# A change to a kernel

A Trainium2 kernel in Tile. Each change is traced through the code before it is run; then its result is given, and at the end why.

## The inputs

From the reference program:

~~~python
kernel_name = 'mk_gnn_resnorm_d2_gnn_r8_6564ee'
_drawn_inputs = setup_inputs
def setup_inputs(seed: int=0):
    np.random.seed(seed)
    _w = jnp.asarray
    def _rec_inputs():
        import jax
        import jax.numpy as jnp
        _gk = jax.random.key(seed)
        x = -0.000202 + 1 * jax.random.normal(jax.random.fold_in(_gk, 1), (12500, 256), jnp.float32)
        src = jax.random.randint(jax.random.fold_in(_gk, 2), (200000,), 0, 12500, jnp.int32)
        dst = jax.random.randint(jax.random.fold_in(_gk, 3), (200000,), 0, 12500, jnp.int32)
        _o = jnp.argsort(dst, stable=True)
        src = src[_o]
        dst = dst[_o]
        return (x, src, dst)
    x, src, dst = _rec_inputs()
    def _L0_gnn_setup():
        import jax, jax.numpy as jnp
        import numpy as np
        N_NODES = 3125
        N_EDGES = 50000
        D = 256
        key = jax.random.key(seed)
        k1, k2, k3, k4, k5 = jax.random.split(key, 5)
        feat = jax.random.normal(k1, (N_NODES, D), dtype=jnp.float32)
        src = jax.random.randint(k2, (N_EDGES,), 0, N_NODES, dtype=jnp.int32)
        dst = jax.random.randint(k3, (N_EDGES,), 0, N_NODES, dtype=jnp.int32)
        a = float(np.sqrt(6.0 / (D + D)))
        W1 = jax.random.uniform(k4, (D, D), minval=-a, maxval=a, dtype=jnp.float32)
        W2 = jax.random.uniform(k5, (D, D), minval=-a, maxval=a, dtype=jnp.float32)
        b = jnp.zeros((D,), dtype=jnp.float32)
        return {'feat': feat, 'W1': W1, 'W2': W2, 'b': b, 'src': src, 'dst': dst}
    _L0_gnn_all = _L0_gnn_setup()
    _L0_gnn_in = {k: v for k, v in _L0_gnn_all.items() if k in ('W1', 'W2', 'b')}
    del _L0_gnn_all
    def _L1_gnn_setup():
        import jax, jax.numpy as jnp
        import numpy as np
        N_NODES = 12500
        N_EDGES = 200000
        IN_DIM = 256
        OUT_DIM = 256
        key = jax.random.key(seed)
        k1, k2, k3 = jax.random.split(key, 3)
        x = jax.random.normal(k1, (N_NODES, IN_DIM), dtype=jnp.float32)
        limit = 0.1 * np.sqrt(6.0 / (IN_DIM + OUT_DIM))
        W = jax.random.uniform(k2, (OUT_DIM, IN_DIM), dtype=jnp.float32, minval=-limit, maxval=limit)
        b = jnp.zeros((OUT_DIM,), dtype=jnp.float32)
        edge_index = jax.random.randint(k3, (2, N_EDGES), 0, N_NODES, dtype=jnp.int64)
        return {'x': x, 'W': W, 'b': b, 'edge_index': edge_index}
    _L1_gnn_all = _L1_gnn_setup()
    _L1_gnn_in = {k: v for k, v in _L1_gnn_all.items() if k in ('W', 'b')}
    del _L1_gnn_all
    return {'x': x, 'src': src, 'dst': dst, 'L0_gnn_W1': _L0_gnn_in['W1'], 'L0_gnn_W2': _L0_gnn_in['W2'], 'L0_gnn_b': _L0_gnn_in['b'], 'L1_gnn_W': _L1_gnn_in['W'], 'L1_gnn_b': _L1_gnn_in['b']}
def setup_inputs(seed=0):
    import zlib
    import numpy as np
    out = dict(_drawn_inputs(seed))
    spreads = {'L0_gnn_b': (0.0, 0.8), 'L1_gnn_b': (0.0, 0.1)}
    factors = {'L0_gnn_W2': 3.893}
    for name, (base, spread) in spreads.items():
        noise = np.random.default_rng([zlib.crc32(name.encode()), seed]).standard_normal(out[name].shape)
        drawn = base * np.exp(spread * noise) if base else spread * noise
        out[name] = jnp.asarray(drawn.astype(out[name].dtype))
    for name, factor in factors.items():
        out[name] = (out[name] * factor).astype(out[name].dtype)
    return out
~~~

## The kernel

This version passes the check below. Parts that the changes do not touch are left out, as marked.

~~~python
from contextlib import ExitStack
import numpy as np
import concourse.bass as bass
import concourse.tile as tile
from concourse import mybir
from concourse._compat import with_exitstack
F32 = mybir.dt.float32
F16 = mybir.dt.float16
I32 = mybir.dt.int32
ALU = mybir.AluOpType
AF = mybir.ActivationFunctionType
AX = mybir.AxisListType
PS = bass.MemoryType.PSUM
DR = bass.MemoryType.DRAM
N = 12500
E = 200000
D = 256
P = 128
NT = (N + P - 1) // P
NPAD = NT * P
NCH = (E + P - 1) // P
NQ = (NCH + P - 1) // P
LOSC = 2048.0
BIG = 3.6e9
ECH = 125
EIT = E // ECH
HC = 100
SB = 5
NSA = 22
SMP = 32
DBG = {}
PTAB = (1, 4)
VTAB = ()
SEG = 4
NPIECE = 8
NBUILD = 11
LEAD = 5
DV1 = 0.12
DV2 = 0.45
ZSIG = 5.0
NP1 = 56
NP2 = 48
KS = 68
GB = 4
GU = 2
LAU = 5
WGRP = 0.6
WBUILD = 0.35
WBUILD0 = 0.8
WEXP = 0.3
SH1 = 0.0
SH2 = 0.0
PB = 4
PC = 18
PCAP = PC * P
NG = 25
NS = 32 * NT
def rows_of(t):
    return min(P, N - t * P)
def seg_windows():
    nn = SEG * P
# ... lines 62 to 67 left out
    for k in range(KS):
        e0, e1 = k * P, (k + 1) * P - 1
        lo = int(np.searchsorted(up[1:], e0, side="right"))
        hi = int(np.searchsorted(dn[:nn], e1, side="right")) - 1
        lo = max(0, min(lo, nn - 1))
        hi = max(lo, min(hi, nn - 1))
        win.append((lo // 32, hi // 32))
    return win
WIN = seg_windows()
MW = 32 * max(b - a + 1 for a, b in WIN)
FIRST, LAST = {}, {}
# ... lines 79 to 108 left out
def gnn_kernel(ctx, tc, x, src, dst, W1, W2, b0, W, b1, c_16, c_32, c_sel, c_tri, out):
    nc = tc.nc
    V, A, T_, G_ = nc.vector, nc.scalar, nc.tensor, nc.gpsimd
    cp = ctx.enter_context(tc.tile_pool(name="const", bufs=1))
    dp = ctx.enter_context(tc.tile_pool(name="dram", bufs=1, space=DR))
    tab1 = dp.tile([N, 2 * D], F16, name="tab1")
    tab2 = dp.tile([N, 2 * D], F16, name="tab2")
    x1d = dp.tile([N, D], F32, name="x1d")
    k16 = cp.tile([P, sum(w for _, w in C16)], F16, name="k16")
    nc.sync.dma_start(k16, c_16)
    k32 = cp.tile([P, sum(w for _, w in C32)], F32, name="k32")
# ... lines 120 to 133 left out
    ones = cp.tile([P, 1], F32, name="ones")
    V.memset(ones, 1.0)
    ones16 = cp.tile([P, 1], F16, name="ones16")
    V.memset(ones16, 1.0)
    w1s = cp.tile([P, 2, D], F32, name="w1s")
    w2s = cp.tile([P, 2, D], F32, name="w2s")
    wts = cp.tile([P, 2, D], F32, name="wts")
    b0s = cp.tile([P, D], F32, name="b0s")
    b1s = cp.tile([P, D], F32, name="b1s")
    NSEG = NP1 // SEG
    NPE = NT - NP2
    NPBT = (NPE + PB - 1) // PB
    srcI = cp.tile([P, NSEG * KS], I32, name="srcI")
    drelP = cp.tile([P, NSEG * KS, 2], F16, name="drelP")
    dslP = cp.tile([P, NPE, NG, 2], F16, name="dslP")
    ovS = cp.tile([P, NPBT], I32, name="ovS")
    ovD = cp.tile([P, NPBT, 2], F16, name="ovD")
    ssl = dp.tile([NPE, NT, 32], F16, name="ssl")
    starts = cp.tile([1, NT + NSEG], I32, name="starts")
    r = cp.tile([P, NT], F32, name="r")
    r2k = cp.tile([P, NT], F32, name="r2k")
    rlo = cp.tile([P, NT], F32, name="rlo")
    mask = cp.tile([P, NT], F32, name="mask")
    deg = cp.tile([P, NT], F32, name="deg")
    V.memset(deg, 0.0)
    rdeg = cp.tile([P, NT], F32, name="rdeg")
    bfac = cp.tile([P, NT], F32, name="bfac")
    eps = cp.tile([P, 1], F32, name="eps")
    V.memset(eps, 1e-5)
    mxs = cp.tile([P, NT], F32, name="mxs")
    V.memset(mxs, 0.0)
    bad = cp.tile([1, 1], I32, name="bad")
    TG = 7
    Tt = [cp.tile([P, min(TG, NT - t0), 2 * D], F16, name=f"T{t0}") for t0 in range(0, NT, TG)]
    V.memset(Tt[-1][64:, (NT - 1) % TG], 0.0)
    def trow(b):
        return Tt[b // TG][:, b % TG]
    def pairs(ap, g, h):
        return ap[:, :, None, :].to_broadcast([P, g, h, 2])
    def iot(ap, g, h):
        return ap.rearrange("p (h t) -> p h t", t=2)[:, None].to_broadcast([P, g, h, 2])
    def halves(ap):
        return ap.rearrange("p c (h t) -> p c h t", t=2)
    def xrow(b):
        return Tt[b // TG][:, b % TG].bitcast(F32)
    def load_x(t0):
        xt = Tt[t0 // TG].bitcast(F32)
        g = min(TG, NT - t0)
        gf = g if t0 + g < NT else g - 1
        nc.scalar.dma_start(xt[:, :gf], x[t0 * P:(t0 + gf) * P].rearrange("(g p) d -> p g d", p=P))
        if gf < g:
            nc.scalar.dma_start(xt[:N - (NT - 1) * P, gf], x[(NT - 1) * P:N])
    xgroups = list(range(0, NT, TG))
    with tc.tile_pool(name="p0", bufs=2) as p0, \
            tc.tile_pool(name="oh", bufs=2) as ohp, \
            tc.tile_pool(name="selp", bufs=1) as selp, \
            tc.tile_pool(name="p0ps", bufs=2, space=PS) as pp, \
            tc.tile_pool(name="dfps", bufs=3, space=PS) as dfp, \
            tc.tile_pool(name="hps", bufs=1, space=PS) as hp:
        sel = selp.tile([P, ECH, HC], F16, name="sel")
        for c0 in range(0, ECH, 25):
            nc.scalar.dma_start(sel[:ECH + 1, c0:c0 + 25].rearrange("p c h -> p (c h)"), c_sel[:, c0 * HC:(c0 + 25) * HC])
        wl = selp.tile([P, 2, D], F32, name="wl")
        dall = selp.tile([P, EIT], I32, name="dall")
        def side_loads():
            nc.scalar.dma_start(w1s, W1.rearrange("(k p) n -> p k n", p=P))
            nc.scalar.dma_start(w2s, W2.rearrange("(k p) n -> p k n", p=P))
            nc.scalar.dma_start(b0s, b0[None, :].to_broadcast([P, D]))
            nc.scalar.dma_start(b1s, b1[None, :].to_broadcast([P, D]))
            nc.scalar.dma_start(wl, W.rearrange("(o p) i -> p o i", p=P))
            nc.scalar.dma_start(dall[:ECH], dst.rearrange("(p c) -> p c", p=ECH))
        def side_work():
            for ib in range(2):
                wps = pp.tile([P, D], F32, name="wps", tag="tp")
# ... lines 208 to 211 left out
            dsm = selp.tile([P, ns], I32, name="dsm")
            V.tensor_single_scalar(dsm[:ECH], dall[:ECH].rearrange("p (a b) -> p a b", b=SMP)[:, :, 0], 7,
                                   op=ALU.logical_shift_right)
            dsf = selp.tile([P, ns, 2], F16, name="dsf")
            V.tensor_copy(dsf[:ECH], dsm[:ECH, :, None].to_broadcast([ECH, ns, 2]))
            cmp = selp.tile([P, ns, NT], F16, name="cmp")
            V.tensor_tensor(out=halves(cmp)[:ECH], in0=pairs(dsf, ns, NT // 2)[:ECH], in1=iot(iota16[:, :NT], ns, NT // 2)[:ECH],
                            op=ALU.is_lt)
            cps = hp.tile([1, NT], F32, name="cps")
            for i in range(ns):
                T_.matmul(cps, ones16[:ECH], cmp[:ECH, i], start=(i == 0), stop=(i == ns - 1))
            sf = selp.tile([1, NT], F32, name="sf")
# ... lines 224 to 228 left out
        hist = hp.tile([P, NT], F32, name="hist")
        hth = hp.tile([P, HC], F32, name="hth")
# ... lines 231 to 233 left out
        for q in range(nq):
            nr = min(ECH, EIT - q * ECH)
            e0 = q * ECH * ECH
            sl = p0.tile([P, ECH], I32, name="sl", bufs=4)
            nc.sync.dma_start(sl[:nr], src[e0:e0 + nr * ECH].rearrange("(c e) -> c e", e=ECH))
            hiI = p0.tile([P, ECH], I32, name="hiI")
            loI = p0.tile([P, ECH], I32, name="loI")
            V.tensor_single_scalar(hiI[:nr], sl[:nr], 7, op=ALU.logical_shift_right)
            V.tensor_single_scalar(loI[:nr], sl[:nr], 127, op=ALU.bitwise_and)
            hi = p0.tile([P, ECH], F16, name="hi")
            lo = p0.tile([P, ECH], F16, name="lo")
# ... lines 245 to 249 left out
            tp = pp.tile([P, 2, P], F16, name="tp", tag="tp")
# ... lines 251 to 253 left out
            lP = p0.tile([P, ECH, 2], F16, name="lP")
            V.tensor_copy(lP[:ECH, :nr], tp[:ECH, 0, :nr, None].to_broadcast([ECH, nr, 2]))
            if nd:
                hP = p0.tile([P, ECH, 2], F16, name="hP")
                V.tensor_copy(hP[:ECH, :nd], tp[:ECH, 1, na * SB:nr, None].to_broadcast([ECH, nd, 2]))
                ohh = ohp.tile([P, ECH - NSA * SB, NT], F16, name="ohh")
# ... lines 260 to 263 left out
            def ahead(sb):
                ohl = ohp.tile([P, SB, P], F16, name="ohl", bufs=5)
# ... lines 266 to 269 left out
                if sb < na:
                    df = dfp.tile([P, SB * HC], F32, name="df")
                    T_.matmul(df[:ECH], hi[:ECH + 1], sel[:ECH + 1, sb * SB:(sb + 1) * SB].rearrange("p c h -> p (c h)"),
                              start=True, stop=True)
                    th = ohp.tile([P, SB, HC], F16, name="th", bufs=4)
# ... lines 275 to 292 left out
        hd = selp.tile([P, NT], F32, name="hd")
        hcp = selp.tile([P, HC], F32, name="hcp")
# ... lines 295 to 302 left out
    def transposes(pool, dstt, srcs, R):
        ps = pool.tile([P, len(srcs) * 2, P], F32, name="zTp", tag="zm")
        for j, s in enumerate(srcs):
            for h in range(2):
                T_.transpose(ps[:, 2 * j + h, :R], s[:R, h * P:(h + 1) * P], ident[:R, :R])
        A.copy(dstt[:, :, :R], ps[:, :, :R])
    def drain(gen):
        try:
            while True:
                next(gen)
        except StopIteration as s_:
            return s_.value
    def ln_stats(np_, z, R):
        st = np_.tile([P, 6], F32, name="st")
        V.bn_stats(st[:R], z[:R])
        mv = np_.tile([P, 2], F32, name="mv")
        V.bn_aggr(mv[:R], st[:R])
        rs = np_.tile([P, 1], F32, name="rs")
        A.activation(rs[:R], mv[:R, 1:2], AF.Sqrt, bias=eps[:R])
        V.reciprocal(rs[:R], rs[:R])
        return mv, rs
    def node1(np_, zps, ops, xt, rS, mk, R):
        z1 = np_.tile([P, D], F32, name="z1")
        V.tensor_tensor(out=z1[:R], in0=xt[:R], in1=rS[:R], op=ALU.add)
        z2 = np_.tile([P, D], F32, name="z2")
        V.tensor_tensor(out=z2[:R], in0=xt[:R], in1=rS[:R], op=ALU.mult)
        yield
        zT = np_.tile([P, 4, P], F32, name="zT", tag="zT")
        transposes(zps, zT, [z1, z2], R)
        yield
        ops_ = ops.tile([P, D], F32, name="mm", tag="zm")
# ... lines 334 to 337 left out
        e = np_.tile([P, D], F32, name="e", tag="e")
# ... lines 339 to 341 left out
        sq = np_.tile([P, D], F16, name="sqe", tag="sqe")
        ss = np_.tile([P, 1], F32, name="ss")
# ... lines 344 to 348 left out
        z = np_.tile([P, D], F32, name="z", tag="z")
# ... lines 350 to 352 left out
    def node2(np_, zps, ops, x1t, S2, rd, bf, R):
        zT = np_.tile([P, 2, P], F32, name="zT2", tag="zT")
        transposes(zps, zT, [S2], R)
        yield
        mm = ops.tile([P, D], F32, name="mm", tag="zm")
# ... lines 358 to 360 left out
        u = np_.tile([P, D], F32, name="u", tag="z1")
        V.scalar_tensor_tensor(u[:R], b1s[:R], bf, x1t[:R], op0=ALU.mult, op1=ALU.add)
        z = np_.tile([P, D], F32, name="zz", tag="z")
# ... lines 364 to 366 left out
        o = np_.tile([P, D], F32, name="o", tag="z2")
        V.tensor_scalar(o[:R], z[:R], mv[:R, 0:1], rs[:R], op0=ALU.subtract, op1=ALU.mult)
        return o
    with tc.tile_pool(name="gath", bufs=8) as gp, tc.tile_pool(name="mp", bufs=10) as mp, \
            tc.tile_pool(name="noda", bufs=1) as npa, tc.tile_pool(name="nodb", bufs=1) as npb, \
            tc.tile_pool(name="one", bufs=1) as o1, \
            tc.tile_pool(name="two", bufs=2) as o2, \
            tc.tile_pool(name="gsb", bufs=3) as gsb, \
            tc.tile_pool(name="sps", bufs=2, space=PS) as sp, \
            tc.tile_pool(name="spe", bufs=1, space=PS) as spe, \
            tc.tile_pool(name="gps", bufs=3, space=PS) as gps, \
            tc.tile_pool(name="zps", bufs=1, space=PS) as zps, \
            tc.tile_pool(name="tps", bufs=1, space=PS) as tps:
        xts = {}
        def nload(lay, np_, t):
            R = rows_of(t)
            xt = np_.tile([P, D], F32, name="xt", tag="xt", bufs=2)
            nc.sync.dma_start(xt[:R], (x if lay == 0 else x1d)[t * P:t * P + R])
            xts[t] = xt
        def fn1(np_, t, S):
            R = rows_of(t)
            c = slice(t, t + 1)
            xt = xts.pop(t)
            sq = np_.tile([P, D], F16, name="sqx", tag="sqe")
            A.activation(sq[:R], xt[:R], AF.Square, accum_out=mxs[:R, t:t + 1])
            V.tensor_scalar(mask[:R, c], deg[:R, c], 0.5, None, op0=ALU.is_gt)
            sl = np_.tile([P, D], F32, name="slo", tag="e")
            A.activation(sl[:R], S[:R, D:], AF.Copy, scale=rlo[:R, c])
            rS = np_.tile([P, D], F32, name="rS", tag="z")
# ... lines 396 to 399 left out
            x1t = np_.tile([P, D], F32, name="x1t", tag="z2")
            V.tensor_scalar(x1t[:R], z[:R], mv[:R, 0:1], rs[:R], op0=ALU.subtract, op1=ALU.mult)
            row = np_.tile([P, 2, D], F16, name="row2")
            A.copy(row[:R, 0], x1t[:R])
            d = np_.tile([P, D], F32, name="dif", tag="z1")
# ... lines 405 to 408 left out
        def fn2(np_, t, S):
            R = rows_of(t)
# ... lines 411 to 415 left out
            sl = np_.tile([P, D], F32, name="slo2", tag="e")
            A.activation(sl[:R], S[:R, D:], AF.Copy, scale=1.0 / LOSC)
            S2 = np_.tile([P, D], F32, name="S2", tag="z")
# ... lines 419 to 423 left out
        def start_reg(i, top):
            if not chain:
                return nc.sync.value_load(starts[0:1, i:i + 1], min_val=0, max_val=top)
            with tc.issue_after(chain[-1].ins):
                return nc.sync.value_load(starts[0:1, i:i + 1], min_val=0, max_val=top)
        gens = {}
        def step(t):
            g = gens.get(t)
            if g is not None and next(g, 0) == 0:
                gens.pop(t)
        def begin(t, g):
            gens[t] = g
            step(t)
        def seg_prep(s):
            rv = start_reg(NT + s, E - KS * P)
            sl = o1.tile([P, P], I32, name="ssl_")
            dl = o1.tile([P, P], I32, name="sdl_")
            nc.sync.dma_start(sl[:KS], src[bass.ds(rv, KS * P)].rearrange("(c e) -> c e", e=P))
            chain.append(nc.sync.dma_start(dl[:KS], dst[bass.ds(rv, KS * P)].rearrange("(c e) -> c e", e=P)))
            sf = o1.tile([P, P], F32, name="ssf")
            A.copy(sf[:KS], sl[:KS])
            df = o1.tile([P, P], F16, name="sdf")
            V.tensor_scalar(df[:KS], dl[:KS], base[:KS], float(s * SEG * P), op0=ALU.subtract, op1=ALU.subtract)
            ps = tps.tile([P, P], F32, name="pt", tag="pt")
            T_.transpose(ps[:, :KS], sf[:KS], ident[:KS, :KS])
            V.tensor_copy(srcI[:, s * KS:(s + 1) * KS], ps[:, :KS])
            pd = tps.tile([P, P], F16, name="pd", tag="pt")
            T_.transpose(pd[:, :KS], df[:KS], ident16[:KS, :KS])
            V.tensor_copy(drelP[:, s * KS:(s + 1) * KS], pd[:, :KS, None].to_broadcast([P, KS, 2]))
        def pool_stream(lay, nseg):
# ... lines 454 to 456 left out
            def masks(s, b):
                k0 = b * GB
                c0 = s * KS + k0
                wb = 32 * max(WIN[k][1] - WIN[k][0] + 1 for k in range(k0, k0 + GB))
                m = mp.tile([P, GB, MW], F16, name="M")
                V.tensor_tensor(out=halves(m[:, :, :wb]), in0=iot(iota16[:, :wb], GB, wb // 2),
                                in1=pairs(drelP[:, c0:c0 + GB], GB, wb // 2), op=ALU.is_equal)
                M[s, b] = m
            def front(s, u):
                c0 = s * KS + u * GU
                rt = gp.tile([P, GU, 2 * D], F16, name="rowt")
                Rw[s, u] = rt
                for i in range(GU):
                    G_.indirect_dma_start(out=rt[:, i], out_offset=None, in_=tab[:, :],
                                          in_offset=bass.IndirectOffsetOnAxis(ap=srcI[:, c0 + i:c0 + i + 1], axis=0),
                                          bounds_check=N - 1, oob_is_err=False)
            def degs(s, i):
                t = s * SEG + i
                dg = tps.tile([P, 1], F32, name="dg", tag="pt")
                for blk in range(4 * i, 4 * i + 4):
                    for k in range(FIRST[blk], LAST[blk] + 1):
                        o = 32 * (blk - WIN[k][0])
                        T_.matmul(dg[32 * (blk % 4):32 * (blk % 4) + 32], M[s, k // GB][:, k % GB, o:o + 32], ones16,
                                  start=(k == FIRST[blk]), stop=(k == LAST[blk]))
                V.tensor_copy(deg[:, t:t + 1], dg)
            def back(s, u):
                for i in range(GU):
                    k = u * GU + i
                    for blk in range(WIN[k][0], WIN[k][1] + 1):
                        t, j = s * SEG + blk // 4, blk % 4
                        if t not in S:
                            S[t] = sp.tile([P, 2 * D], F32, name="S")
                            nload(lay, npb, t)
                        o = 32 * (blk - WIN[k][0])
                        T_.matmul(S[t][32 * j:32 * j + 32], M[s, k // GB][:, k % GB, o:o + 32], Rw[s, u][:, i],
                                  start=(k == FIRST[blk]), stop=(k == LAST[blk]))
            NU = KS // GU
            units = [(s, u) for s in range(nseg) for u in range(NU)]
            tile_last = [max(LAST[4 * i + j] for j in range(4)) // GU for i in range(SEG)]
            for n in range(len(units) + LAU):
                if n < len(units):
                    s, u = units[n]
                    if lay == 0 and u == NU // 2 and s + 1 < nseg:
                        L.append((0, lambda s=s: seg_prep(s + 1)))
                    if u % (GB // GU) == 0:
                        L.append((0, lambda s=s, b=u * GU // GB: masks(s, b)))
                    L.append((1, lambda s=s, u=u: front(s, u)))
                    if lay == 0:
                        for i in range(SEG):
                            if tile_last[i] == u:
                                L.append((0, lambda s=s, i=i: degs(s, i)))
                if n >= LAU:
                    s, u = units[n - LAU]
                    L.append((0, lambda s=s, u=u: back(s, u)))
                    for i in range(SEG):
                        if tile_last[i] == u:
                            L.append((0, lambda t=s * SEG + i: begin(t, fn(npb, t, S.pop(t)))))
                            pend += [s * SEG + i] * NPIECE
                    if pend:
                        L.append((0, lambda t=pend.pop(0): step(t)))
            L.extend((0, lambda t=t: step(t)) for t in pend)
            return L
        def bsize(pb):
            return min(PB, NPE - pb * PB)
        prep = {}
        def pe_load(pb):
            n = bsize(pb)
            sI = o2.tile([P, PB, PC], I32, name="psI")
            dI = o2.tile([P, PB, PC], I32, name="pdI")
            if n < PB:
                V.memset(sI, 0)
                V.memset(dI, 0)
            for i in range(n):
                t = NP2 + pb * PB + i
                rv = start_reg(t, E - PCAP)
                nc.sync.dma_start(sI[:, i], src[bass.ds(rv, PCAP)].rearrange("(p c) -> p c", c=PC))
                chain.append(nc.sync.dma_start(dI[:, i], dst[bass.ds(rv, PCAP)].rearrange("(p c) -> p c", c=PC)))
            prep[pb] = dict(s=sI, d=dI)
        def pe_prep(pb):
            t0 = NP2 + pb * PB
            q = prep[pb]
            n = bsize(pb)
            dl = o1.tile([P, PB, PC], F32, name="pdl")
            V.scalar_tensor_tensor(dl, q["d"], float(t0 * P), off, op0=ALU.subtract, op1=ALU.subtract)
            v = o1.tile([P, PB, PC], F32, name="pv")
            V.tensor_scalar(v, dl, 0.0, None, op0=ALU.is_ge)
            V.scalar_tensor_tensor(v, dl, 128.0, v, op0=ALU.is_lt, op1=ALU.mult)
            if n < PB:
                V.memset(v[:, n:], 0.0)
            hI = o1.tile([P, PB, PC], I32, name="phI")
            V.tensor_single_scalar(hI, q["s"], 7, op=ALU.logical_shift_right)
            bP = o2.tile([P, PB, PC, 2], F16, name="pbP")
            V.scalar_tensor_tensor(bP, v[:, :, :, None].to_broadcast([P, PB, PC, 2]), -512.0,
                                   hI[:, :, :, None].to_broadcast([P, PB, PC, 2]), op0=ALU.mult, op1=ALU.add)
            b16 = o2.tile([P, PB, PC], F16, name="pb16")
            V.tensor_copy(b16, bP[:, :, :, 0])
            lI = o1.tile([P, PB, PC], I32, name="plI")
            V.tensor_single_scalar(lI, q["s"], 127, op=ALU.bitwise_and)
            lP = o2.tile([P, PB, PC, 2], F16, name="plP")
            V.tensor_scalar(lP, lI[:, :, :, None].to_broadcast([P, PB, PC, 2]), 1.0, None, op0=ALU.add)
            dP = o2.tile([P, PB, PC, 2], F16, name="pdP")
            V.tensor_scalar(dP, dl[:, :, :, None].to_broadcast([P, PB, PC, 2]), 1.0, None, op0=ALU.add)
            code = o2.tile([P, PB, PC], F32, name="pcode")
            V.scalar_tensor_tensor(code, q["s"], 1024.0, dl, op0=ALU.mult, op1=ALU.add)
            V.scalar_tensor_tensor(code, code, 1.0, off, op0=ALU.add, op1=ALU.add)
            V.tensor_tensor(out=code, in0=code, in1=v, op=ALU.mult)
            rk = o2.tile([P, PB, PC], F32, name="prk")
            if n < PB:
                V.memset(rk, 0.0)
            q.update(b=bP, b16=b16, l=lP, dp=dP, code=code, rk=rk)
        def pe_build(pb, i):
            q = prep[pb]
            oh = o1.tile([P, PC, NT], F16, name="pohb")
            V.tensor_tensor(out=halves(oh[:, :, :NT]), in0=iot(iotab, PC, NT // 2), in1=pairs(q["b"][:, i], PC, NT // 2),
                            op=ALU.is_equal)
            pf = tps.tile([P, NT], F32, name="pf", tag="pt")
            for c in range(PC):
                T_.matmul(pf, triu16, oh[:, c, :NT], start=(c == 0), stop=(c == PC - 1))
            rs = o1.tile([P, PC], F32, name="prs")
            jk = o1.tile([P, NT], F16, name="pjk")
            for c in range(PC):
                if c % 3 == 0:
                    yield
                V.scalar_tensor_tensor(jk, pf, 1.0, oh[:, c, :NT], op0=ALU.mult, op1=ALU.mult, accum_out=rs[:, c:c + 1])
            yield
            eq = o1.tile([P, PC, PC], F16, name="peq")
            V.tensor_tensor(out=halves(eq), in0=iot(q["b16"][:, i], PC, PC // 2), in1=pairs(q["b"][:, i], PC, PC // 2),
                            op=ALU.is_equal)
            V.tensor_tensor(out=eq, in0=eq, in1=low, op=ALU.mult)
            wr = o1.tile([P, PC], F32, name="pwr")
            V.tensor_reduce(wr, eq, axis=AX.X, op=ALU.add)
            V.tensor_tensor(out=q["rk"][:, i], in0=wr, in1=rs, op=ALU.add)
            yield
            n = pb * PB + i
            rP = o1.tile([P, PC, 2], F16, name="prP")
            V.tensor_copy(rP, q["rk"][:, i, :, None].to_broadcast([P, PC, 2]))
            ohr = o1.tile([P, PC, 32], F16, name="pohr")
            V.tensor_tensor(out=halves(ohr), in0=iot(iota16[:, :32], PC, 16), in1=pairs(rP, PC, 16), op=ALU.is_equal)
            rh = o1.tile([P, PC, 64], F16, name="prh")
            V.tensor_tensor(out=halves(rh[:, :, :32]), in0=halves(ohr), in1=pairs(q["l"][:, i], PC, 16), op=ALU.mult)
            V.tensor_tensor(out=halves(rh[:, :, 32:]), in0=halves(ohr), in1=pairs(q["dp"][:, i], PC, 16), op=ALU.mult)
            yield
            sd = tps.tile([P, 64], F32, name="sd", tag="pt")
            for c in range(PC):
                T_.matmul(sd[:NT], oh[:, c, :NT], rh[:, c], start=(c == 0), stop=(c == PC - 1))
            s16 = o2.tile([P, 64], F16, name="ps16")
            A.copy(s16[:NT], sd[:NT])
            nc.sync.dma_start(ssl[n], s16[:NT, :32])
            yield
            dd = tps.tile([P, NG], F32, name="dd", tag="pt")
            for j in range(4):
                T_.matmul(dd[32 * j:32 * j + 32], s16[:NT, 32:], ej[:NT, j], start=True, stop=True)
            A.copy(dslP[:, n], dd[:, :, None].to_broadcast([P, NG, 2]))
        def pe_ovf(pb):
            q = prep[pb]
            sc = o1.tile([P, PB, PC], F32, name="psc")
            V.scalar_tensor_tensor(sc, q["rk"], 31.5, q["code"], op0=ALU.is_gt, op1=ALU.mult)
            m8 = o1.tile([P, 8], F32, name="pm8")
            V.max(out=m8, in_=sc.rearrange("p a b -> p (a b)"))
            pr = o1.tile([P, 8], F32, name="ppr")
            cn = o1.tile([P, 1], F32, name="pcn")
            c16 = o1.tile([P, 1], F16, name="pc16")
            V.tensor_scalar(pr, m8, 0.5, None, op0=ALU.is_gt)
            V.tensor_reduce(cn, pr, axis=AX.X, op=ALU.add)
            po = tps.tile([P, 1], F32, name="po", tag="pt")
            V.tensor_copy(c16, cn)
            T_.matmul(po, triu16, c16, start=True, stop=True)
            sb = o1.tile([P, 1], F32, name="psb")
            V.tensor_copy(sb, po)
            KO = 4
            pc = tps.tile([P, 1], F32, name="pc", tag="pt")
            for k in range(KO):
                oo = o1.tile([P, P], F32, name="poo")
                V.tensor_scalar(oo, iota16[:, :P], sb, float(k), op0=ALU.subtract, op1=ALU.is_equal)
                T_.matmul(pc, oo, m8[:, k:k + 1], start=(k == 0), stop=(k == KO - 1))
            ci = o1.tile([P, 1], I32, name="pci")
            V.tensor_scalar(ci, pc, 1.0, None, op0=ALU.subtract)
            cm = o1.tile([P, 1], I32, name="pcm")
            V.tensor_scalar(cm, pc, 1.0, 0.0, op0=ALU.subtract, op1=ALU.max)
            V.tensor_single_scalar(ovS[:, pb:pb + 1], cm, 10, op=ALU.logical_shift_right)
            V.tensor_single_scalar(cm, ci, 1023, op=ALU.bitwise_and)
            V.tensor_copy(ovD[:, pb], cm.to_broadcast([P, 2]))
            prep.pop(pb)
        ov = {}
        def ov_gather(lay, pb):
            g = o1.tile([P, 2 * D], F16, name="ovg")
            G_.indirect_dma_start(out=g, out_offset=None, in_=(tab1 if lay == 0 else tab2)[:, :],
                                  in_offset=bass.IndirectOffsetOnAxis(ap=ovS[:, pb:pb + 1], axis=0),
                                  bounds_check=N - 1, oob_is_err=False)
            m = o1.tile([P, 1, PB * P], F16, name="ovm")
            V.tensor_tensor(out=halves(m), in0=iot(iota16, 1, PB * P // 2), in1=pairs(ovD[:, pb:pb + 1], 1, PB * P // 2),
                            op=ALU.is_equal)
            ov[pb] = (g, m)
        ex = {}
        HG = ((0, 13), (13, NG))
        def expand(n, h):
            g0, g1 = HG[h]
            s0, s1 = P * g0, min(P * g1, NS)
            bc = o2.tile([P, 13 * P], F16, name="bc", bufs=3)
            nc.sync.dma_start(bc[:, :s1 - s0], ssl[n].rearrange("b r -> (b r)")[s0:s1][None, :].to_broadcast([P, s1 - s0]))
            V.tensor_scalar(bc[:, :s1 - s0], bc[:, :s1 - s0], pid1, None, op0=ALU.is_equal)
            od = o2.tile([P, 13, P], F16, name="od", bufs=2)
            V.tensor_tensor(out=halves(od[:, :g1 - g0]), in0=iot(iota1, g1 - g0, 64),
                            in1=pairs(dslP[:, n, g0:g1], g1 - g0, 64), op=ALU.is_equal)
            ex[n, h] = (bc, od)
        dgp = {}
        def pe_deg(n, h):
            pb, i = divmod(n, PB)
            t = NP2 + n
            bc, od = ex[n, h]
            g0, g1 = HG[h]
            if h == 0:
                dgp[n] = tps.tile([P, 2], F32, name="dg2", tag="pt")
            for g in range(g0, g1):
                K = min(P, (NT - 4 * g) * 32)
                T_.matmul(dgp[n][:, h:h + 1], od[:K, g - g0], ones16[:K], start=(g == g0), stop=(g == g1 - 1 and h == 0))
            if h == 1:
                T_.matmul(dgp[n][:, 1:2], ov[pb][1][:, 0, i * P:(i + 1) * P], ones16, start=False, stop=True)
                V.tensor_reduce(deg[:, t:t + 1], dgp.pop(n), axis=AX.X, op=ALU.add)
        cur = {}
        def group(lay, n, g, ei):
            h = int(g >= HG[1][0])
            bc, od = ex[n, h]
            g0 = HG[h][0]
            K = min(P, (NT - 4 * g) * 32)
            gp_ = gps.tile([P, 2 * D], F32, name="Gp")
            for j in range(4):
                b = 4 * g + j
                if b < NT:
                    T_.matmul(gp_[32 * j:32 * j + 32], bc[:, 32 * b - P * g0:32 * b - P * g0 + 32], trow(b), start=True, stop=True)
            gs = gsb.tile([P, 2 * D], F16, name="Gs")
            if ei:
                V.tensor_copy(gs[:K], gp_[:K])
            else:
                A.copy(gs[:K], gp_[:K])
            if g == 0:
                cur[n] = spe.tile([P, 2 * D], F32, name="Spe")
                nload(lay, npa, NP2 + n)
            T_.matmul(cur[n], od[:K, g - g0], gs[:K], start=(g == 0), stop=False)
        def finish(lay, n):
            pb, i = divmod(n, PB)
            g, m = ov[pb]
            S = cur.pop(n)
            T_.matmul(S, m[:, 0, i * P:(i + 1) * P], g, start=False, stop=True)
            begin(NP2 + n, (fn1 if lay == 0 else fn2)(npa, NP2 + n, S))
        builds = {}
        def bstep(n):
            g = builds.get(n)
            if g is None:
                g = builds[n] = pe_build(*divmod(n, PB))
            next(g, None)
        def pe_stream(lay, order, build, dvf):
            todo = []
            for n in order:
                f = []
                if n in build:
                    pb, i = divmod(n, PB)
                    if i == 0:
                        f += [(1, lambda pb=pb: pe_load(pb)), (1, lambda pb=pb: pe_prep(pb))]
                    f += [(WBUILD0 if n < order[0] + PB and lay == 0 else WBUILD, lambda n=n: bstep(n))] * NBUILD
                    if i == bsize(pb) - 1:
                        f.append((1, lambda pb=pb: pe_ovf(pb)))
                todo.append(f)
            first = min((k for k, f in enumerate(todo) if f), default=len(order))
            slot = [[] for _ in range(len(order) + 1)]
            for k, f in enumerate(todo):
                at = k - LEAD
                if first == 0 and k < PB:
                    at = -1 if k < 2 else 0
                slot[max(at + 1, 0 if k < 2 else 1)] += f
            def front(k):
                if k >= len(order):
                    return []
                n = order[k]
                pb, i = divmod(n, PB)
                f = [(0, lambda pb=pb: ov_gather(lay, pb))] if i == 0 and k else []
                for h in range(2):
                    f.append((WEXP, lambda n=n, h=h: expand(n, h)))
                return f
            def late(k):
                if lay or k >= len(order):
                    return []
                return [(0.4, lambda n=order[k], h=h: pe_deg(n, h)) for h in range(2)]
            pro = slot[0] + front(0)
            L = []
            for k, n in enumerate(order):
                gr = [(WGRP, lambda n=n, g=g: group(lay, n, g, int((g + 1) * dvf) > int(g * dvf))) for g in range(NG)]
                nd = [(0, lambda t=NP2 + order[k - 1]: step(t))] * NPIECE if k else []
                parts = [gr, front(k + 1), slot[k + 1], nd]
                L += merge(parts)
                if k == 0:
                    L += [(0, lambda pb=n // PB: ov_gather(lay, pb))]
                L += late(k) + [(0, lambda n=n: finish(lay, n))]
            L += [(0, lambda t=NP2 + order[-1]: step(t))] * NPIECE
            return pro, L
        def wmerge(sa, sb, shift):
            ta, tb = sum(w for w, _ in sa), sum(w for w, _ in sb)
            out_, i, j, pa, pb = [], 0, 0, 0.0, 0.0
            while i < len(sa) or j < len(sb):
                if j >= len(sb) or (i < len(sa) and pa / ta <= shift + pb / tb):
                    out_.append(sa[i][1])
                    pa += sa[i][0]
                    i += 1
                else:
                    out_.append(sb[j][1])
                    pb += sb[j][0]
                    j += 1
            return out_
        def merge(streams):
            out_, pos = [], [0] * len(streams)
            tot = sum(map(len, streams))
            for _ in range(tot):
                c = min((k for k in range(len(streams)) if pos[k] < len(streams[k])),
                        key=lambda k: (pos[k] + 0.5) / len(streams[k]))
                out_.append(streams[c][pos[c]])
                pos[c] += 1
            return out_
        def flags():
            fl = o1.tile([P, NT], F32, name="fl")
            V.tensor_scalar(fl, mxs, BIG, None, op0=ALU.is_lt)
            fs = o1.tile([P, 2], F32, name="fs")
# ... lines 778 to 783 left out
            fp = tps.tile([1, 2], F32, name="fp", tag="pt")
            T_.matmul(fp, ones, fs, start=True, stop=True)
            f2 = o1.tile([1, 2], F32, name="f2")
            V.tensor_scalar(f2[:, 0:1], fp[:, 0:1], P * NT - 0.5, None, op0=ALU.is_lt)
            V.tensor_scalar(f2[:, 1:2], fp[:, 1:2], float(E), None, op0=ALU.not_equal)
            V.tensor_tensor(out=bad, in0=f2[:, 0:1], in1=f2[:, 1:2], op=ALU.max)
        n1 = NP1 - NP2
        def table(t):
            R = rows_of(t)
            row = trow(t)
            y2 = gp.tile([P, GU, 2 * D], F16, name="rowt")[:, 0].bitcast(F32)
            if t % 7 in PTAB:
                G_.tensor_scalar(y2[:R], xrow(t)[:R], r2k[:R, t:t + 1], None, op0=ALU.mult)
            elif t % 7 in VTAB:
                V.tensor_scalar(y2[:R], xrow(t)[:R], r2k[:R, t:t + 1], None, op0=ALU.mult)
            else:
                A.activation(y2[:R], xrow(t)[:R], AF.Copy, scale=r2k[:R, t:t + 1])
            A.activation(row[:R, :D], y2[:R], AF.Copy, scale=1.0 / LOSC)
            V.scalar_tensor_tensor(row[:R, D:], row[:R, :D], -LOSC, y2[:R], op0=ALU.mult, op1=ALU.add)
            if t % TG == TG - 1 or t == NT - 1:
                ti = t // TG
                t0 = ti * TG
                g = t - t0 + 1 - int(R < P)
                nc.sync.dma_start(tab1[t0 * P:(t0 + g) * P].rearrange("(g p) d -> p g d", p=P), Tt[ti][:, :g])
                if R < P:
                    nc.sync.dma_start(tab1[t * P:t * P + R], row[:R])
        pro, rest = pe_stream(0, list(range(n1, NPE)), set(range(n1, NPE)), DV1)
        for f in merge([[lambda t=t: table(t) for t in range(NT)], [lambda: seg_prep(0)] + [f for _, f in pro]]):
            f()
        for f in wmerge(rest, pool_stream(0, NP1 // SEG), SH1):
            f()
        flags()
        for ti, t0 in enumerate(range(0, NT, TG)):
            g = min(TG, NT - t0)
            gf = g if t0 + g < NT else g - 1
            nc.sync.dma_start(Tt[ti][:, :gf], tab2[t0 * P:(t0 + gf) * P].rearrange("(g p) d -> p g d", p=P))
            if gf < g:
                nc.sync.dma_start(Tt[ti][:N - (NT - 1) * P, gf], tab2[(NT - 1) * P:N])
# ... lines 822 to 825 left out
def general_path(tc, nc, dp, cp, bad, x, src, dst, r, ident, c_tri, b0s, b1s, node1, node2, drain, out):
    C = D + 1
    ytab = dp.tile([N, C], F32, name="ytab")
    acc = dp.tile([N, C], F32, name="acc")
    rd = dp.tile([N, 1], F32, name="rd")
    flag = nc.values_load(bad[0:1, 0:1], min_val=0, max_val=1)
    NF = NT - 1
    with tc.If(flag > 0):
        with tc.tile_pool(name="f", bufs=1) as f, tc.tile_pool(name="fz", bufs=1, space=PS) as fz, \
                tc.tile_pool(name="fo", bufs=1, space=PS) as fo, tc.tile_pool(name="fq", bufs=1, space=PS) as fq:
            tri = f.tile([P, P], F32, name="tri")
            nc.sync.dma_start(tri, c_tri)
            for t in range(NT):
                R = rows_of(t)
                nc.sync.dma_start(rd[t * P:t * P + R], r[:R, t:t + 1])
            def each_tile(fn):
                with tc.For_i(0, NF * P, P) as o:
                    fn(o, P)
                fn(NF * P, N - NF * P)
            def sl(ap, o, R):
                return ap[bass.ds(o, R)] if not isinstance(o, int) else ap[o:o + R]
            def prep(o, R):
                xt = f.tile([P, D], F32, name="fx")
                nc.sync.dma_start(xt[:R], sl(x, o, R))
                rc = f.tile([P, 1], F32, name="frc")
                nc.sync.dma_start(rc[:R], sl(rd, o, R))
                y = f.tile([P, C], F32, name="fy")
                nc.vector.memset(y, 1.0)
                nc.vector.tensor_scalar(y[:R, :D], xt[:R], rc[:R], None, op0=ALU.mult)
                nc.sync.dma_start(sl(ytab, o, R), y[:R])
                clear(o, R)
            def clear(o, R):
                zr = f.tile([P, C], F32, name="fzr")
                nc.vector.memset(zr, 0.0)
                nc.sync.dma_start(sl(acc, o, R), zr[:R])
            def edges():
                with tc.For_i(0, E, ECH) as o:
                    si = f.tile([P, 1], I32, name="fsi")
                    di = f.tile([P, 1], I32, name="fdi")
                    nc.sync.dma_start(si[:ECH], src[bass.ds(o, ECH)].rearrange("(p o) -> p o", o=1))
                    nc.sync.dma_start(di[:ECH], dst[bass.ds(o, ECH)].rearrange("(p o) -> p o", o=1))
                    df = f.tile([P, 1], F32, name="fdf")
                    nc.vector.tensor_copy(df[:ECH], di[:ECH])
                    db = f.tile([P, P], F32, name="fdb")
                    nc.vector.tensor_copy(db[:ECH, :ECH], df[:ECH].to_broadcast([ECH, ECH]))
                    dT = fq.tile([P, P], F32, name="fdT")
                    nc.tensor.transpose(dT[:ECH, :ECH], db[:ECH, :ECH], ident[:ECH, :ECH])
                    A = f.tile([P, P], F32, name="fA")
                    nc.vector.tensor_scalar(A[:ECH, :ECH], dT[:ECH, :ECH], df[:ECH], None, op0=ALU.is_equal)
                    B = f.tile([P, P], F32, name="fB")
                    nc.vector.tensor_tensor(out=B[:ECH, :ECH], in0=A[:ECH, :ECH], in1=tri[:ECH, :ECH], op=ALU.mult)
                    cb = f.tile([P, 1], F32, name="fcb")
                    nc.vector.tensor_reduce(cb[:ECH], B[:ECH, :ECH], axis=AX.X, op=ALU.add)
                    wf = f.tile([P, 1], F32, name="fwf")
                    nc.vector.scalar_tensor_tensor(wf[:ECH], cb[:ECH], 65536.0, df[:ECH], op0=ALU.mult, op1=ALU.add)
                    wi = f.tile([P, 1], I32, name="fwi")
                    nc.vector.tensor_copy(wi[:ECH], wf[:ECH])
                    G = f.tile([P, C], F32, name="fG")
# ... lines 884 to 887 left out
                    cur = f.tile([P, C], F32, name="fcur")
# ... lines 889 to 892 left out
                    tot = fq.tile([P, C], F32, name="ftot")
                    nc.tensor.matmul(tot[:ECH], A[:ECH, :ECH], G[:ECH], start=True, stop=True)
                    nw = f.tile([P, C], F32, name="fnw")
# ... lines 896 to 899 left out
            def fin1(o, R):
                xt = f.tile([P, D], F32, name="fx")
                nc.sync.dma_start(xt[:R], sl(x, o, R))
                rc = f.tile([P, 1], F32, name="frc")
                nc.sync.dma_start(rc[:R], sl(rd, o, R))
                S = f.tile([P, C], F32, name="fS")
                nc.sync.dma_start(S[:R], sl(acc, o, R))
                mk = f.tile([P, 1], F32, name="fmk")
                nc.vector.tensor_scalar(mk[:R], S[:R, D:], 0.5, None, op0=ALU.is_gt)
                rS = f.tile([P, D], F32, name="frS")
                nc.vector.tensor_scalar(rS[:R], S[:R, :D], rc[:R], None, op0=ALU.mult)
                z, mv, rs = drain(node1(f, fz, fo, xt, rS, mk[:R], R))
                y = f.tile([P, C], F32, name="fy")
# ... lines 913 to 915 left out
            def fin2(o, R):
                xt = f.tile([P, C], F32, name="fx2")
                nc.sync.dma_start(xt[:R], sl(ytab, o, R))
                S = f.tile([P, C], F32, name="fS")
                nc.sync.dma_start(S[:R], sl(acc, o, R))
                g1 = f.tile([P, 1], F32, name="fg1")
                nc.vector.tensor_scalar(g1[:R], S[:R, D:], 1.0, None, op0=ALU.add)
                nc.vector.reciprocal(g1[:R], g1[:R])
                g2 = f.tile([P, 1], F32, name="fg2")
                nc.vector.tensor_tensor(out=g2[:R], in0=g1[:R], in1=S[:R, D:], op=ALU.mult)
                o_ = drain(node2(f, fz, fo, xt[:, :D], S, g1[:R], g2[:R], R))
                nc.sync.dma_start(sl(out, o, R), o_[:R])
# ... lines 928 to 933 left out
_INS = ["x", "src", "dst", "L0_gnn_W1", "L0_gnn_W2", "L0_gnn_b", "L1_gnn_W", "L1_gnn_b"]
_OUTS = [((N, D), "float32")]
def kernel(**inputs):
# ... lines 937 to 946 left out
    for name, a in arrays.items():
        args.append(nc.dram_tensor(name, a.shape, _mybir.dt.from_np(a.dtype), kind="ExternalInput").ap())
    for i, (shape, dtype) in enumerate(_OUTS):
        dt = _mybir.dt.from_np(np.dtype(dtype))
        args.append(nc.dram_tensor(f"out_{i}_dram", shape, dt, kind="ExternalOutput").ap())
# ... lines 952 to 957 left out
~~~

## The check

Each version is built for the chip and then run in the instruction-level simulator with its race detector on. The run must end, and the outputs must be finite and agree with the reference within bounds. A version can fail by a data race, a semaphore race, a deadlock, NaN or inf, wrong values, a read of memory that it has not written, or a refusal by the build. The simulator fills memory that was never written with NaN and refuses most reads of bytes that still belong to an earlier tile. Tile gives a tile its slot at its first write; tiles of one tag take their slots in the order in which the code first writes them, while other ready work may be reordered; a deadlock over slots is found when the kernel is built.

## Change 1, to the kernel above

~~~diff
--- before.py
+++ after.py
@@ -142,7 +142,16 @@
     b1s = cp.tile([P, D], F32, name="b1s")
     NSEG = NP1 // SEG
     NPE = NT - NP2
-    NPBT = (NPE + PB - 1) // PB
+    n1 = NP1 - NP2
+    batches = []
+    for lo_, hi_, head in ((0, n1, PB), (n1, NPE, 2)):
+        n = lo_
+        while n < hi_:
+            w = min(head if n == lo_ else PB, hi_ - n)
+            batches.append((n, w))
+            n += w
+    NPBT = len(batches)
+    where = {n0 + i: (pb, i) for pb, (n0, w) in enumerate(batches) for i in range(w)}
     srcI = cp.tile([P, NSEG * KS], I32, name="srcI")
     drelP = cp.tile([P, NSEG * KS, 2], F16, name="drelP")
     dslP = cp.tile([P, NPE, NG, 2], F16, name="dslP")
@@ -517,7 +526,7 @@
             L.extend((0, lambda t=t: step(t)) for t in pend)
             return L
         def bsize(pb):
-            return min(PB, NPE - pb * PB)
+            return batches[pb][1]
         prep = {}
         def pe_load(pb):
             n = bsize(pb)
@@ -527,13 +536,13 @@
                 V.memset(sI, 0)
                 V.memset(dI, 0)
             for i in range(n):
-                t = NP2 + pb * PB + i
+                t = NP2 + batches[pb][0] + i
                 rv = start_reg(t, E - PCAP)
                 nc.sync.dma_start(sI[:, i], src[bass.ds(rv, PCAP)].rearrange("(p c) -> p c", c=PC))
                 chain.append(nc.sync.dma_start(dI[:, i], dst[bass.ds(rv, PCAP)].rearrange("(p c) -> p c", c=PC)))
             prep[pb] = dict(s=sI, d=dI)
         def pe_prep(pb):
-            t0 = NP2 + pb * PB
+            t0 = NP2 + batches[pb][0]
             q = prep[pb]
             n = bsize(pb)
             dl = o1.tile([P, PB, PC], F32, name="pdl")
@@ -587,7 +596,7 @@
             V.tensor_reduce(wr, eq, axis=AX.X, op=ALU.add)
             V.tensor_tensor(out=q["rk"][:, i], in0=wr, in1=rs, op=ALU.add)
             yield
-            n = pb * PB + i
+            n = batches[pb][0] + i
             rP = o1.tile([P, PC, 2], F16, name="prP")
             V.tensor_copy(rP, q["rk"][:, i, :, None].to_broadcast([P, PC, 2]))
             ohr = o1.tile([P, PC, 32], F16, name="pohr")
@@ -661,7 +670,7 @@
             ex[n, h] = (bc, od)
         dgp = {}
         def pe_deg(n, h):
-            pb, i = divmod(n, PB)
+            pb, i = where[n]
             t = NP2 + n
             bc, od = ex[n, h]
             g0, g1 = HG[h]
@@ -694,7 +703,7 @@
                 nload(lay, npa, NP2 + n)
             T_.matmul(cur[n], od[:K, g - g0], gs[:K], start=(g == 0), stop=False)
         def finish(lay, n):
-            pb, i = divmod(n, PB)
+            pb, i = where[n]
             g, m = ov[pb]
             S = cur.pop(n)
             T_.matmul(S, m[:, 0, i * P:(i + 1) * P], g, start=False, stop=True)
@@ -703,17 +712,17 @@
         def bstep(n):
             g = builds.get(n)
             if g is None:
-                g = builds[n] = pe_build(*divmod(n, PB))
+                g = builds[n] = pe_build(*where[n])
             next(g, None)
         def pe_stream(lay, order, build, dvf):
             todo = []
             for n in order:
                 f = []
                 if n in build:
-                    pb, i = divmod(n, PB)
+                    pb, i = where[n]
                     if i == 0:
                         f += [(1, lambda pb=pb: pe_load(pb)), (1, lambda pb=pb: pe_prep(pb))]
-                    f += [(WBUILD0 if n < order[0] + PB and lay == 0 else WBUILD, lambda n=n: bstep(n))] * NBUILD
+                    f += [(WBUILD0 if n < order[0] + 8 and lay == 0 else WBUILD, lambda n=n: bstep(n))] * NBUILD
                     if i == bsize(pb) - 1:
                         f.append((1, lambda pb=pb: pe_ovf(pb)))
                 todo.append(f)
@@ -721,15 +730,15 @@
             slot = [[] for _ in range(len(order) + 1)]
             for k, f in enumerate(todo):
                 at = k - LEAD
-                if first == 0 and k < PB:
-                    at = -1 if k < 2 else 0
-                slot[max(at + 1, 0 if k < 2 else 1)] += f
+                if first == 0 and k < 8:
+                    at = k // 2 - 1
+                slot[at + 1] += f
             def front(k):
                 if k >= len(order):
                     return []
                 n = order[k]
-                pb, i = divmod(n, PB)
-                f = [(0, lambda pb=pb: ov_gather(lay, pb))] if i == 0 and k else []
+                pb, i = where[n]
+                f = [(0, lambda pb=pb: ov_gather(lay, pb))] if i == 0 else []
                 for h in range(2):
                     f.append((WEXP, lambda n=n, h=h: expand(n, h)))
                 return f
@@ -744,8 +753,6 @@
                 nd = [(0, lambda t=NP2 + order[k - 1]: step(t))] * NPIECE if k else []
                 parts = [gr, front(k + 1), slot[k + 1], nd]
                 L += merge(parts)
-                if k == 0:
-                    L += [(0, lambda pb=n // PB: ov_gather(lay, pb))]
                 L += late(k) + [(0, lambda n=n: finish(lay, n))]
             L += [(0, lambda t=NP2 + order[-1]: step(t))] * NPIECE
             return pro, L
@@ -787,7 +794,6 @@
             V.tensor_scalar(f2[:, 0:1], fp[:, 0:1], P * NT - 0.5, None, op0=ALU.is_lt)
             V.tensor_scalar(f2[:, 1:2], fp[:, 1:2], float(E), None, op0=ALU.not_equal)
             V.tensor_tensor(out=bad, in0=f2[:, 0:1], in1=f2[:, 1:2], op=ALU.max)
-        n1 = NP1 - NP2
         def table(t):
             R = rows_of(t)
             row = trow(t)
~~~

### Trace

1. The hunks, in order.
- Setup: `n1` moves up; `batches`, `where` and a new `NPBT` are formed. They size `ovS`, `ovD` and the batch numbering.
- `bsize` takes the batch width from `batches[pb][1]`; `pe_load`, `pe_prep` and `pe_build` take the batch start from `batches[pb][0]`. Touched: tiles `psI`/`pdI`, and `ssl[n]`, `dslP[:, n]`.
- `pe_deg`, `finish`, `bstep` and `pe_stream` use `where[n]` in place of `divmod`.
- The weight test becomes `n < order[0] + 8`; only the merge order can change.
- Slot placement: `at = k // 2 - 1` for the first eight, and `slot[at + 1] += f` without the `max`.
- `front`: the `and k` condition is dropped, so the first batch's `ov_gather` moves into `front(0)`.
- The `ov_gather` after the first merge is removed; the later `n1` is removed.

2. Batch table. `NT` = 98, `NPE` = 50, `n1` = 8. Range (0, 8) with head 4 gives (0,4), (4,4). Range (8, 50) with head 2 gives (8,2), (10,4), (14,4), ..., (46,4). That is 2 + 1 + 10 = 13 batches, and the old count was ceil(50/4) = 13, so `ovS` and `ovD` keep their shapes. `where[8]` = (2,0), `where[9]` = (2,1), `where[10]` = (3,0), `where[13]` = (3,3), `where[14]` = (4,0), `where[49]` = (12,3). Each n appears once.

3. Is the short batch handled? Batch 2 now has n = 2 < `PB`. `V.memset(sI, 0)`, `V.memset(dI, 0)`, `V.memset(v[:, n:], 0.0)` and `V.memset(rk, 0.0)` cover columns 2 and 3. Before, batch 12 took the same path. Destinations are counted from `t0 = NP2 + batches[pb][0]`, and the mask slice `m[:, 0, i * P:(i + 1) * P]` uses the matching `i`. The renumbering agrees on both sides.

4. Do the new function-level names `n`, `w`, `head` disturb a closure? The printed users of `n` are parameters, loop variables or assigned locals, and the lambdas bind by default argument. No conflict in the printed lines.

5. Can `slot[at + 1]` go negative? With `first == 0`: k = 0,1 go to slot 0; 2,3 to slot 1; 4,5 to slot 2; 6,7 to slot 3; k = 8 has `at` = 3 and goes to slot 4; k = 41 goes to slot 37. With `first` nonzero, k < 4 gives a negative index; `f` is empty there when `first` is at least 4, so it adds nothing. The layer 1 call is in left-out lines, so its order is not decided here.

6. Is each node built before `expand` reads `ssl[n]` and `dslP[:, n]`? `slot[0]` precedes `front(0)` in `pro`. Iteration k emits both `front(k + 1)` and `slot[k + 1]`.
- k = 1 is built in slot 0, before `front(1)` in iteration 0.
- k = 2, 3 are built in slot 1, iteration 0; `front(2)` comes in iteration 1.
- k = 4, 5 are built in iteration 1; `front(4)` comes in iteration 3.
- k = 8 is built in iteration 3; `front(8)` comes in iteration 7.

The eleven steps fit: `pe_build` has 6 + 1 + 1 + 1 + 1 yields and one final piece. Node order holds.

7. Does each batch's `pe_ovf` precede its `ov_gather`? `pe_ovf(pb)` sits at the end of the list of the last node of the batch and is the only printed writer of `ovS[:, pb:pb + 1]` and `ovD[:, pb]`.
- Batch 2: last node k = 1, slot 0, in `pro`; the gather is in `front(0)`, afterwards. Ordered.
- Batch 3: nodes k = 2..5. The last, k = 5, has `at` = 5 // 2 − 1 = 1, so `pe_ovf(3)` is in slot 2, emitted in iteration k = 1. `front(2)` has `order[2]` = 10, `where[10]` = (3, 0), `i == 0`, so it begins with `ov_gather(0, 3)`, and it too is emitted in iteration k = 1.

Both are in `parts = [gr, front(k + 1), slot[k + 1], nd]`. `merge` takes by (pos + 0.5)/len. `front(2)` has 3 entries, so the gather has key 0.5/3 = 0.167. `slot[2]` has 11 + 11 + 1 = 23 entries, so `pe_ovf(3)` has key 22.5/23 = 0.978. The gather is written out well before `pe_ovf(3)`.

8. Could anything else have filled column 3? `ovS = cp.tile([P, NPBT], I32, name="ovS")` and `ovD` have no memset in the printed setup around them; `pe_ovf(2)` writes column 2 only. Dependencies follow code order, so `pe_ovf(3)` becomes a write after the gather's read, made to wait for it, rather than its producer. Thus no race arises, but `ap=ovS[:, pb:pb + 1]` and `pairs(ovD[:, pb:pb + 1], ...)` read bytes never written, on every schedule. With garbage indices beyond `N - 1` and `oob_is_err=False`, rows of `ovg` may also remain unwritten, and `finish` feeds that tile to the matmul. The old code closed this: batch 3 was k = 4..7, its overflow in slot 3 (iteration 2), its gather in iteration 3.

9. Batch 4: k = 6..9; k = 9 goes to slot 5, iteration 4, and `front(6)` comes in iteration 5. Later batches of four start at k = 10, 14, ...; the last node k = 13 goes to slot 9, iteration 8, while `front(10)` comes in iteration 9. Only batch 3 is early.

10. The moved first gather: does `tab1` exist when it runs? `pro` of layer 0 is merged with 98 `table` calls. The second list is `seg_prep` plus 2 + 22 + 1 + 3 = 29 entries. `ov_gather(0, 2)` is at position 26, key 26.5/29 = 0.914. `table(89)` has key 89.5/98 = 0.913 and `table(90)` 0.923. So tables 90..97 come later, and with `if t % TG == TG - 1 or t == NT - 1` the groups starting at tiles 84 and 91 are stored after the gather in code order. Rows from 10752 up are unwritten then. The removed call ran after all tables.

Whether a fetched row falls there depends on data: about 21 edges per tile pair against a limit of 32, so only few overflow edges exist, and padding reads row 0. This one is possible; if the whole source view is checked, it is certain.

11. Slots: could the single `ovg` slot deadlock? The next batch's gather waits for the previous batch's `finish`, whose matmul does not depend on that gather, and ready work may pass it. For the first trips, batch 2's last `finish` is k = 1 and needs its own groups and batch 2's gather and mask, not batch 3's gather. No cycle is seen.

12. Weighing. The certain fault is in step 7: layer 0, batch 3, overflow indices and offsets read before their only writer. Step 10 comes earlier in time and has the same nature, a read of unwritten table rows, but may not be touched. Both are ordered accesses, so a race report is unlikely; NaN in the values is the runner-up. The expected outcome is a refused read of unwritten memory.

Verdict before the run: it reads memory that it has not written, or goes out of bounds (chance of passing: 4 in 100).

### Result

The version read memory that it had not written, or went out of bounds.

~~~text
RuntimeError: Attempt to read data for sbuf tensor ovS_79 (id: 18) accessed memory that's uninitialized
~~~

## Trying a fix

Step 7 found it: `ovS_79` is the tile `ovS`, read by `ov_gather(0, 3)` before `pe_ovf(3)` fills its column. A repair must put every gather after its `pe_ovf` and, for step 10, after the tables; emitting it after its first node's merge does both.

~~~diff
--- before.py
+++ after.py
@@ -738,6 +738,5 @@
                     return []
                 n = order[k]
-                pb, i = where[n]
-                f = [(0, lambda pb=pb: ov_gather(lay, pb))] if i == 0 else []
+                f = []
                 for h in range(2):
                     f.append((WEXP, lambda n=n, h=h: expand(n, h)))
@@ -754,4 +753,7 @@
                 parts = [gr, front(k + 1), slot[k + 1], nd]
                 L += merge(parts)
+                pb, i = where[n]
+                if i == 0:
+                    L += [(0, lambda pb=pb: ov_gather(lay, pb))]
                 L += late(k) + [(0, lambda n=n: finish(lay, n))]
             L += [(0, lambda t=NP2 + order[-1]: step(t))] * NPIECE
~~~

Batch 3 now fills its column in iteration 1 and gathers in iteration 2; batch 2 gathers in iteration 0, after all `table` calls. Each gather still precedes `late(k)` and `finish`, and follows the previous batch's last `finish`, so the single `ovg` and `ovm` slots gain no cycle. No tile or space is added. What remains is a hidden fault in the new build placement, such as a slot deadlock, or in the left-out layer 1 call. Chance of passing: 87 in 100.

The patched version passed the check.

The run confirms that with both edits the check passes; the patched version was not run on a chip. By the code the patch cures the fault. It gives up the first gather's place in the prologue and each later gather's place in the merge of the iteration before, where the single `ovg` slot made it wait for the previous batch's last `finish` in any case. Issuing the gather just before `L += merge(parts)` would also follow the overflow writes in layer 0. No run tested the first gather's move alone, so step 10 is unproven.

## Why change 1 failed

A tile column must be written, in code order, before the call that reads it: the order of the calls fixes which access is the producer. The message gives the rule, and the code the place. What protected column 3 before was that its overflow step was emitted in iteration 2 and its gather in iteration 3.

A chip would take arbitrary row indices and offsets, so batch 3's overflow edges would be lost or false. The count against `E` in `flags` might divert to the general path; not run.

The trace in hindsight. Steps 7 and 8 decided it, and both hold. Recounted: 13 batches, 11 build pieces, 23 entries in `slot[2]`, 29 in the prologue list.

The result settles that no initial fill of `ovS` is hidden, and that the build ended, so step 11's slot doubt is closed. Step 10's second fault, the first gather ahead of the stores of rows from 10752 up, was not reported and was never tested alone; the patched version lacks it, because that gather now stands in `L`, after every `table` call. Step 5 rested on the left-out layer 1 call; the patched version passed with that call as it stands.

To carry over. When work is regrouped into batches and its schedule slots are recomputed, place for each batch the last producer (`pe_ovf`) and the first consumer (`ov_gather`) by iteration and merge key; the short first batch shifts where the next one starts.
